# A change to a kernel

A Trainium2 kernel in Tile. Each change is traced through the code before it is run; then its result is given, and at the end why.

## The inputs

The reference program's inputs, by name, type and shape:

~~~text
L0_attn_x: float32 [32, 256, 128]
L0_attn_Wkqv: float32 [16, 128, 264]
L0_attn_bkqv: float32 [16, 264]
L0_attn_Wp: float32 [128, 128]
L0_attn_bp: float32 [128]
L0_ffn_gate_w: float32 [16, 128]
L0_ffn_e_bias: float32 [16]
L0_ffn_gate_proj: float32 [16, 64, 128]
L0_ffn_up_proj: float32 [16, 64, 128]
L0_ffn_down_proj: float32 [16, 128, 64]
L0_ffn_shared_gate_w: float32 [64, 128]
L0_ffn_shared_up_w: float32 [64, 128]
L0_ffn_shared_down_w: float32 [128, 64]
L1_attn_wq: float32 [128, 128]
L1_attn_wk: float32 [128, 128]
L1_attn_wv: float32 [128, 128]
L1_attn_wo: float32 [128, 128]
L1_ffn_w1: float32 [128, 512]
L1_ffn_b1: float32 [512]
L1_ffn_w2: float32 [512, 128]
L1_ffn_b2: float32 [128]
~~~

## The kernel

This version passes the check below. Parts that the changes do not touch are left out, as marked.

~~~python
import math
from contextlib import ExitStack
import concourse.bass as bass
import concourse.tile as tile
from concourse import mybir
from concourse._compat import with_exitstack
from concourse.masks import make_identity
F32 = mybir.dt.float32
BF16 = mybir.dt.bfloat16
AF = mybir.ActivationFunctionType
ALU = mybir.AluOpType
AX = mybir.AxisListType
PSUM = bass.MemoryType.PSUM
P = 128
B, N, D = 32, 256, 128
T = B * N
TG = 4
GT = TG * P
NG = T // GT
QUAD = 4
EPS = 1e-5
H = 16
DH = D // H
ROWS = 32
HG = P // ROWS
NHG = H // HG
# ... lines 27 to 32 left out
class Net:
    def __init__(self, ctx, tc, w, out):
        self.tc, self.nc, self.w, self.out = tc, tc.nc, w, out
        nc = self.nc
        self.const = const = ctx.enter_context(tc.tile_pool(name="const", bufs=1))
        self.ident = const.tile([P, P], F32, name="ident")
        make_identity(nc, self.ident)
        self.eps = const.tile([P, 1], F32, name="eps")
        nc.gpsimd.memset(self.eps, EPS)
        self.xg = []
        x = w["x"]
        for g in range(NG):
            t = const.tile([P, TG, D], F32, name=f"x{g}")
            eng = nc.sync if g % 2 == 0 else nc.gpsimd
            eng.dma_start(out=t, in_=x[g * GT : (g + 1) * GT, :].rearrange("(t p) d -> p t d", p=P))
            self.xg.append(t)
# ... lines 49 to 58 left out
    def stats(self, pool, quad):
        nc = self.nc
        n = QUAD * TG
        mv = pool.tile([P, n, 2], F32, tag="mv", name=f"mv{quad}")
        for i in range(n):
            st = pool.tile([P, nc.vector.BN_STATS_DIM], F32, tag="st", bufs=4, name=f"st{quad}_{i}")
            nc.vector.bn_stats(st, self.xg[quad * QUAD + i // TG][:, i % TG, :])
            nc.vector.bn_aggr(mv[:, i, :], st)
        rstd = pool.tile([P, n], F32, tag="rstd", name=f"rstd{quad}")
        nc.scalar.activation(rstd, mv[:, :, 1], AF.Sqrt, bias=self.eps)
        nc.vector.reciprocal(rstd, rstd)
        return mv, rstd
    def normed(self, pool, psum, tag, g, mv, rstd, bufs=2):
        nc = self.nc
        xn = pool.tile([P, TG, D], F32, tag="xn", bufs=2, name=f"xn{g}")
        for t in range(TG):
            i = (g % QUAD) * TG + t
            nc.vector.tensor_scalar(
                xn[:, t, :], self.xg[g][:, t, :], mv[:, i, 0:1], rstd[:, i : i + 1], ALU.subtract, ALU.mult
            )
        ps = psum.tile([P, GT], F32, tag=tag, name=f"xnT_ps{g}")
        for t in range(TG):
            nc.tensor.transpose(ps[:, t * P : (t + 1) * P], xn[:, t, :], self.ident)
        xT = pool.tile([P, GT], F32, tag="xT", bufs=bufs, name=f"xT{g}")
        nc.scalar.copy(xT, ps)
        return xT
    def add_transposed(self, pool, psum, tag, g, yT):
        nc = self.nc
        ps = psum.tile([P, TG, D], F32, tag=tag, name=f"y_ps{g}")
        for t in range(TG):
            nc.tensor.transpose(ps[:, t, :], yT[:, t * P : (t + 1) * P], self.ident)
        nc.vector.tensor_add(self.xg[g], ps, self.xg[g])
    def value_tiles(self, pool, n):
        nc = self.nc
        tiles = []
        for i in range(2):
            va = pool.tile([P, n, H, ROWS], F32, name=f"va{i}")
            nc.gpsimd.memset(va, 0.0)
            nc.gpsimd.memset(va[:, :, :, DH : DH + 1], 1.0)
            tiles.append(va)
        return tiles
    def causal_attention(self, prep):
        nc, tc = self.nc, self.tc
        scale = 1.0 / math.sqrt(D)
        with (
            tc.tile_pool(name="a0w", bufs=1) as wp,
            tc.tile_pool(name="a0", bufs=2) as pool,
            tc.tile_pool(name="a0ps", bufs=2, space=PSUM) as psum,
        ):
            w_v = wp.tile([P, D], F32, name="w_v")
            m_all = wp.tile([P, H, D], F32, name="m_all")
            m_bias = wp.tile([P, H], F32, name="m_bias")
            c_w = wp.tile([P, H], F32, name="c_w")
# ... lines 112 to 115 left out
            mask = wp.tile([P, N], F32, name="mask")
            nc.gpsimd.memset(mask, 0.0)
            nc.gpsimd.affine_select(
                out=mask, in_=mask, pattern=[[-1, N]], compare_op=ALU.is_ge,
                fill=MASKED, base=P, channel_multiplier=1,
            )
            vas = self.value_tiles(wp, TG)
            w_p = self.load(wp, "wp")
            halves = []
            for i in range(2):
                half = [
                    pool.tile([P, HG, N], F32, tag=t, bufs=3, name=f"{n}{i}").rearrange("p h (l d) -> p (h l) d", l=2)
                    for t, n in (("p1", "wq"), ("pa", "wk"))
                ]
                for h in range(0, H // 2, HG):
                    for x, n, eng in zip(half, ("wq", "wk"), (nc.scalar, nc.sync)):
                        o = i * H // 2 + h
                        eng.dma_start(out=x[:, h : h + HG], in_=self.w[n][:, o : o + HG])
                halves.append(half)
            bk, bq = self.load(wp, "bk"), self.load(wp, "bq")
            nc.scalar.dma_start(out=w_v, in_=self.w["wv"])
            vecs = psum.tile([P, 3, H], F32, tag="pj", name="vecs")
            for h in range(0, H, HG):
                wq, wk = (x[:, h % (H // 2) : h % (H // 2) + HG] for x in halves[h // (H // 2)])
                ps = psum.tile([P, HG, D], F32, tag="s", bufs=3, name=f"m_ps{h}")
                for j in range(HG):
                    nc.tensor.matmul(ps[:, j], wq[:, j], wk[:, j], start=True, stop=True)
                nc.scalar.copy(m_all[:, h : h + HG], ps)
            for h in range(H):
                wq, wk = (x[:, h % (H // 2)] for x in halves[h // (H // 2)])
                nc.tensor.matmul(vecs[:, 0, h : h + 1], wk, bq[:, h : h + 1], start=True, stop=True)
                nc.tensor.matmul(vecs[:, 1, h : h + 1], wq, bk[:, h : h + 1], start=True, stop=True)
            bb = wp.tile([P, H], F32, name="bb")
            nc.vector.tensor_mul(bb, bq, bk)
            nc.tensor.matmul(vecs[:, 2], ones, bb, start=True, stop=True)
# ... lines 151 to 187 stand in the diff
                hs = slice(hg * HG, (hg + 1) * HG)
                lo = pool.tile([P, 2, HG], F32, tag="lo", bufs=3, name=f"lo_{name}")
                p0 = pool.tile([P, HG, P], F32, tag="p0", bufs=3, name=f"p0_{name}")
                p1 = pool.tile([P, HG, N], F32, tag="p1", bufs=3, name=f"p1_{name}")
                def masked(out, x, m, accum):
                    nc.vector.tensor_tensor_reduce(
                        out=out, in0=x, in1=m, scale=-scale, scalar=3e38, op0=ALU.add, op1=ALU.min, accum_out=accum
                    )
                s0 = psum.tile([P, HG, P], F32, tag="s", bufs=3, name=f"s0_{name}")
                for j in range(HG):
# ... lines 198 to 203 stand in the diff
                        nc.tensor.matmul(
                            s[:, l], tT[:, j + l, o + P : o + N], xT[:, o : o + N], start=True, stop=True
# ... lines 206 to 233 stand in the diff
                va = G["va"]
                for _, _, i, pa, pb in pair:
                    for k in range(2):
                        for j in range(HG):
                            nc.tensor.matmul(
                                av[j * ROWS : (j + 1) * ROWS, i, k * P :], va[:, 2 * i + k, hg * HG + j, :],
# ... lines 240 to 248 stand in the diff
                        nc.tensor.transpose(
                            o_ps[:, hg * HG : (hg + 1) * HG, :].rearrange("p h r -> p (h r)"),
                            oT[:, hg, (2 * i + k) * P : (2 * i + k + 1) * P],
                            self.ident,
                        )
# ... lines 254 to 306 stand in the diff
        self.gate_w, self.e_bias = self.load(keep, "gate_w", nc.gpsimd), self.load_row(keep, "e_bias")
        self.before = {}
        for m in (NE, ng):
            self.before[m] = keep.tile([P, m, m], F32, name=f"before{m}")
            nc.gpsimd.memset(self.before[m], 1.0)
            nc.gpsimd.affine_select(
                out=self.before[m], in_=self.before[m], pattern=[[1, m], [-1, m]], compare_op=ALU.is_gt,
                fill=0.0, base=0, channel_multiplier=0,
            )
        self.xt = [dram.tile([P, GT], F32, name=f"xt{g}") for g in range(NG)]
        self.rows = [dram.tile([NE, GT], F32, name=f"rows{g}") for g in range(NG)]
# ... lines 318 to 320 left out
    def preparation(self, quad, pool, psum, tag):
        nc = self.nc
        n = QUAD * TG
        ng = NE // NPG
        groups = range(quad * QUAD, (quad + 1) * QUAD)
        def tile_of(name, shape):
            return pool.tile(shape, F32, tag=name, name=f"{name}{quad}")
        mv, rstd = tile_of("rmv", [P, n, 2]), tile_of("rrstd", [P, n])
        s, c = tile_of("score", [P, n, NE]), tile_of("choice", [P, n, NE])
        wt = tile_of("wt", [P, n, NE])
        def statistics(g):
            for t in range(TG):
                st = pool.tile([P, nc.vector.BN_STATS_DIM], F32, tag="rst", bufs=2, name=f"rst{g}_{t}")
                nc.vector.bn_stats(st, self.xg[g][:, t, :])
                nc.vector.bn_aggr(mv[:, (g % QUAD) * TG + t, :], st)
# ... lines 336 to 354 stand in the diff
                    logits[:, t, :], xT[:, t * P : (t + 1) * P], self.gate_w, start=True, stop=True
                )
            part = slice((g % QUAD) * TG, (g % QUAD + 1) * TG)
            nc.scalar.activation(s[:, part], logits, AF.Tanh, scale=0.5)
        def compare(part, x, m, out, name):
            k = part.stop - part.start
            a = x[:, part].unsqueeze(3).to_broadcast([P, k, m, m])
            b = x[:, part].unsqueeze(2).to_broadcast([P, k, m, m])
            gt = pool.tile([P, k, m, m], F32, tag=f"gt{m}", name=f"gt{name}")
            nc.vector.tensor_tensor(gt, b, a, ALU.is_gt)
# ... lines 365 to 369 left out
        def best_groups():
            nc.vector.tensor_scalar(s, s, 0.5, 0.5, ALU.mult, ALU.add)
            nc.vector.tensor_add(c, s, self.e_bias.unsqueeze(1).to_broadcast([P, n, NE]))
            c4 = c.rearrange("p n (g e) -> p (n g) e", e=NPG)
            hi, lo = tile_of("rhi", [P, n * ng, 2]), tile_of("rlo", [P, n * ng, 2])
            nc.vector.tensor_tensor(hi, c4[:, :, 0:2], c4[:, :, 2:4], ALU.max)
            nc.vector.tensor_tensor(lo, c4[:, :, 0:2], c4[:, :, 2:4], ALU.min)
# ... lines 377 to 379 left out
            nc.vector.tensor_tensor(lom, lo[:, :, 0:1], lo[:, :, 1:2], ALU.max)
# ... lines 381 to 389 left out
        def weights(g):
            part = slice((g % QUAD) * TG, (g % QUAD + 1) * TG)
            rank = pool.tile([P, n, NE], F32, tag="rank", name=f"rank{g}")
            compare(part, c, NE, rank, f"e{g}")
            w = wt[:, part]
            nc.vector.scalar_tensor_tensor(w, rank[:, part], TOP_K - 0.5, s[:, part], ALU.is_lt, ALU.mult)
            tot = pool.tile([P, TG, 1], F32, tag="tot", name=f"tot{g}")
            nc.vector.tensor_reduce(tot, w, AX.X, ALU.add)
            nc.vector.tensor_scalar(tot, tot, 1e-20, None, ALU.add)
            nc.vector.reciprocal(tot, tot)
            nc.vector.scalar_tensor_tensor(w, w, SCALING, tot.to_broadcast([P, TG, NE]), ALU.mult, ALU.mult)
        def turned(g):
            ps = psum.tile([NE, GT], F32, tag=tag, name=f"wT_ps{g}")
            for t in range(TG):
                nc.tensor.transpose(ps[:, t * P : (t + 1) * P], wt[:, (g % QUAD) * TG + t, :], self.ident)
            wT = pool.tile([NE, GT], F32, tag="wT", name=f"wT{g}")
            nc.scalar.copy(wT, ps)
            nc.sync.dma_start(out=self.rows[g], in_=wT)
# ... lines 408 to 415 stand in the diff
        self.xc = [dram.tile([P, GT], F32, name=f"xc{g}") for g in range(NG)]
        self.rv = keep.tile([P, NG, TG], F32, name="rv")
        self.ra = keep.tile([P, NG, TG, 2, H], F32, name="ra")
        self.ends = keep.tile([P, 2, NG], F32, name="ends")
        self.flag = keep.tile([1, 1], mybir.dt.int32, name="flag")
    def survey(self, pool, psum, g):
        nc = self.nc
        mv = pool.tile([P, TG, 2], F32, tag="smv", name=f"smv{g}")
        xn = pool.tile([P, TG, D], F32, tag="sxn", bufs=1, name=f"sxn{g}")
        for t in range(TG):
            st = pool.tile([P, nc.vector.BN_STATS_DIM], F32, tag="sst", bufs=4, name=f"sst{g}_{t}")
            nc.vector.bn_stats(st, self.xg[g][:, t, :])
            nc.vector.bn_aggr(mv[:, t, :], st)
            nc.gpsimd.tensor_scalar(xn[:, t, :], self.xg[g][:, t, :], mv[:, t, 0:1], None, ALU.subtract)
        rv = self.rv[:, g]
        nc.vector.tensor_scalar(rv, mv[:, :, 1], EPS, None, ALU.add)
        nc.vector.reciprocal(rv, rv)
        ps = psum.tile([P, GT], F32, tag="w", name=f"xc_ps{g}")
        for t in range(TG):
            nc.tensor.transpose(ps[:, t * P : (t + 1) * P], xn[:, t, :], self.ident)
        xc = pool.tile([P, GT], F32, tag="sxc", name=f"sxc{g}")
        nc.scalar.copy(xc, ps)
        nc.sync.dma_start(out=self.xc[g], in_=xc)
        n2 = pool.tile([P, TG, 2 * H], F32, tag="sn2", name=f"sn2_{g}")
        for i in range(2):
            qk = psum.tile([P, 2, 2 * D], F32, tag="w", name=f"sqk{g}_{i}")
# ... lines 442 to 446 left out
            sq = pool.tile([P, 2, 2 * D], F32, tag="ssq", bufs=1, name=f"ssq{g}_{i}")
            nc.scalar.activation(sq, qk, AF.Square)
            nc.vector.tensor_reduce(
                n2[:, 2 * i : 2 * i + 2], sq.rearrange("p t (h d) -> p t h d", d=DH), AX.X, ALU.add
# ... lines 451 to 455 left out
        nc.vector.tensor_scalar(ra, n2, -1.0, 1.0, ALU.mult, ALU.add)
        nc.vector.reciprocal(ra, ra)
    def survey_result(self, pool, psum):
# ... lines 459 to 466 left out
        ps = psum.tile([1, P], F32, tag="w", name="flag_ps")
        nc.tensor.transpose(ps, least, self.ident)
        nc.vector.tensor_reduce(self.flag, ps, AX.X, ALU.min)
    def experts(self, prep):
        nc, tc = self.nc, self.tc
        NCH = NE * INTER // P
        w_g, w_u, w_d, s_g, s_u, s_d = (self.w_e[n] for n in ("w_g", "w_u", "w_d", "s_g", "s_u", "s_d"))
        with (
            tc.tile_pool(name="mo", bufs=2) as pool,
            tc.tile_pool(name="mops", bufs=2, space=PSUM) as psum,
        ):
            def fetched(g):
                xT = pool.tile([P, GT], F32, tag="xT", bufs=3, name=f"bxT{g}")
                nc.sync.dma_start(out=xT, in_=self.xt[g])
                wb = pool.tile([P, NCH, GT], F32, tag="wb", bufs=3, name=f"wb{g}")
                rows = self.rows[g].rearrange("(c e) t -> e c t", e=2)
                for c in range(0, NCH, 1 if g == 0 else NCH):
                    cs = slice(c, c + 1 if g == 0 else NCH)
                    for e in range(2):
                        nc.sync.dma_start(
                            out=wb[e * INTER : (e + 1) * INTER, cs], in_=rows[e, cs].partition_broadcast(INTER)
                        )
                return xT, wb
            pieces = self.preparation(NG // QUAD - 1, prep, psum, "w")
            ready = fetched(0)
            for g in range(NG):
                xT, wb = ready
                y_ps = psum.tile([P, GT], F32, tag="y", name=f"y_ps{g}")
                for c in range(NCH + 1):
                    if c == 1 and g + 1 < NG:
# ... lines 497 to 502 left out
                    g_ps = psum.tile([P, GT], F32, tag="g", name=f"g_ps{g}_{c}")
                    nc.tensor.matmul(g_ps[:m, :], wg, xT, start=True, stop=True)
                    u_ps = psum.tile([P, GT], F32, tag="u", name=f"u_ps{g}_{c}")
                    nc.tensor.matmul(u_ps[:m, :], wu, xT, start=True, stop=True)
                    act = pool.tile([P, GT], F32, tag="act", bufs=3, name=f"act{g}_{c}")
# ... lines 508 to 512 left out
                    if c % 2 == 1 and pieces:
                        pieces.pop(0)()
                yT = pool.tile([P, GT], F32, tag="yT", name=f"yT{g}")
                nc.scalar.copy(yT, y_ps)
# ... lines 517 to 519 left out
    def queue_after(self, ins, last):
        if last is not None:
            self.tc.add_manual_dep(
                ins.ins, last.ins.name,
# ... lines 524 to 527 left out
    def hyperbolic_attention(self):
# ... lines 529 to 533 left out
        with (
            tc.tile_pool(name="a1w", bufs=1) as wp,
            tc.tile_pool(name="a1", bufs=2) as pool,
            tc.tile_pool(name="a1ps", bufs=2, space=PSUM) as psum,
        ):
            w_qkv, w_o = self.load(wp, "w_qkv"), self.load(wp, "w_o")
            nc.vector.tensor_scalar(w_qkv[:, D : 2 * D], w_qkv[:, D : 2 * D], -4.0, None, ALU.mult)
            vas = []
            for i in range(3):
                va = wp.tile([P, 2, H, ROWS], F32, name=f"va{i}")
                nc.gpsimd.memset(va, 0.0)
                nc.gpsimd.memset(va[:, :, :, DH : DH + 1], 1.0)
                vas.append(va)
# ... lines 547 to 555 left out
            nc.vector.reduce_sum(
                row_of[:, 0:HG], self.ident.rearrange("p (h r) -> p h r", h=HG)[:, :, PART:USED], axis=AX.X
            )
            nc.vector.reduce_sum(only_b, row_of[:, 0:HG], axis=AX.X)
            nc.vector.tensor_scalar(only_a, only_b, -1.0, 1.0, ALU.mult, ALU.add)
            def front(b, xT):
                o = (b % 2) * N
                qk = psum.tile([P, 2, 2, D], F32, tag="m", name=f"qk{b}")
                v_ps = psum.tile([P, 2, D], F32, tag="m", name=f"v1_ps{b}")
                for t in range(2):
                    xt = xT[:, o + t * P : o + (t + 1) * P]
                    nc.tensor.matmul(qk[:, t, :, :], xt, w_qkv[:, 0 : 2 * D], start=True, stop=True)
                    nc.tensor.matmul(v_ps[:, t, :], xt, w_qkv[:, 2 * D :], start=True, stop=True)
                va = vas[b % 3]
                heads = qk.rearrange("p t s (h d) -> p t s h d", h=H)
                nc.vector.tensor_scalar(
                    qa[:, :, :, 0:DH], heads[:, :, 0], LIMIT, -LIMIT, ALU.min, ALU.max
                )
                nc.vector.tensor_scalar(
                    ka[:, :, :, 0:DH], heads[:, :, 1], 4 * LIMIT, -4 * LIMIT, ALU.min, ALU.max
                )
                nc.scalar.copy(va[:, :, :, 0:DH], v_ps.rearrange("p t (h d) -> p t h d", h=H))
                sq = pool.tile([P, 2, 2, H, DH], F32, tag="sq", bufs=1, name=f"sq{b}")
                for s, x in enumerate((qa, ka)):
                    nc.gpsimd.tensor_mul(sq[:, s], x[:, :, :, 0:DH], x[:, :, :, 0:DH])
                n2 = pool.tile([P, 2, 2, H], F32, tag="n2", bufs=1, name=f"n2_{b}")
                nc.vector.tensor_reduce(n2, sq, AX.X, ALU.add)
                nc.gpsimd.tensor_scalar(n2[:, 1], n2[:, 1], 1.0 / 16, None, ALU.mult)
                a = pool.tile([P, 2, 2, H], F32, tag="a", bufs=1, name=f"a{b}")
                pairs = [x.rearrange("p s t (g k i) -> p (s t g) k i", k=2, i=2) for x in (a, n2)]
                for k in range(2):
                    nc.gpsimd.tensor_scalar(
                        pairs[0][:, :, k], pairs[1][:, :, 1 - k], -1.0, 1.0, ALU.mult, ALU.add
                    )
                r = pool.tile([P, 2, 2, H], F32, tag="r", bufs=1, name=f"r{b}")
                nc.gpsimd.tensor_scalar(r, a, 0.0, 1e-19, ALU.is_equal, ALU.mult)
                nc.gpsimd.tensor_add(r, r, a)
                nc.vector.reciprocal(r, r)
# ... lines 594 to 598 left out
                nc.gpsimd.tensor_scalar(qa[:, :, :, 11:12], col(r, 0), -1.0, 0.0, ALU.mult, ALU.max)
                nc.gpsimd.tensor_scalar(qa[:, :, :, 12:13], col(a, 0), 0.0, FAR, ALU.is_ge, ALU.mult)
# ... lines 601 to 606 left out
            def turn(b):
                qA = pool.tile([P, NHG, N], F32, tag="qA", name=f"qA{b}")
                qB = pool.tile([P, NHG, N], F32, tag="qB", name=f"qB{b}")
                kT = pool.tile([P, NHG, N], F32, tag="kT", name=f"kT1_{b}")
                for x in (ka, qa):
                    for hg in range(0, NHG, 2):
                        ps = psum.tile([P, 2, N], F32, tag="m", name=f"T1_ps{b}_{hg}")
                        for j in range(2):
                            for t in range(2):
                                nc.tensor.transpose(
                                    ps[:, j, t * P : (t + 1) * P],
                                    x[:, t, (hg + j) * HG : (hg + j + 1) * HG, :].rearrange("p h r -> p (h r)"),
                                    self.ident,
                                )
                        if x is ka:
                            nc.vector.tensor_copy(kT[:, hg : hg + 2], ps)
                        else:
                            nc.scalar.mul(qA[:, hg : hg + 2], ps, only_a)
                            if hg:
                                nc.vector.tensor_scalar(qB[:, hg : hg + 2], ps, only_b, None, ALU.mult)
                            else:
                                nc.scalar.mul(qB[:, hg : hg + 2], ps, only_b)
                return qA, qB, kT
            def pair(b, hg, j, rows_of, tt):
# ... lines 631 to 652 left out
            def mix(b, hg, c, va, oT):
                av = psum.tile([P, N], F32, tag="m", name=f"av1_{b}_{hg}")
                for kc in range(2):
                    for j in range(HG):
                        nc.tensor.matmul(
                            av[j * ROWS : (j + 1) * ROWS, :], va[:, kc, hg * HG + j, :], c[:, j, kc, :],
                            start=kc == 0, stop=kc == 1,
                        )
                if hg % 2:
                    nc.vector.tensor_copy(oT[:, hg, :], av)
                else:
                    nc.scalar.copy(oT[:, hg, :], av)
            def merge(b, oT):
                g, t0 = b // 2, b % 2 * 2
                sa = pool.tile([P, 2, H, DH], F32, tag="sa", name=f"sa1_{b}")
# ... lines 668 to 678 left out
                sT_ps = psum.tile([P, N], F32, tag="m", name=f"sT1_ps{b}")
# ... lines 680 to 683 left out
                sT = pool.tile([P, N], F32, tag="sT", name=f"sT1_{b}")
                nc.scalar.copy(sT, sT_ps)
                pr = psum.tile([P, 2, D], F32, tag="m", name=f"pr1_{b}")
# ... lines 687 to 691 left out
            def statistics(quad):
                nonlocal acts
                n = QUAD * TG
                mv = pool.tile([P, n, 2], F32, tag="mv", name=f"mv{quad}")
                for i in range(n):
                    st = pool.tile([P, nc.vector.BN_STATS_DIM], F32, tag="st", bufs=4, name=f"st{quad}_{i}")
                    nc.vector.bn_stats(st, self.xg[quad * QUAD + i // TG][:, i % TG, :])
                    nc.vector.bn_aggr(mv[:, i, :], st)
                rstd = pool.tile([P, n], F32, tag="rstd", name=f"rstd{quad}")
                acts = self.queue_after(nc.scalar.activation(rstd, mv[:, :, 1], AF.Sqrt, bias=self.eps), acts)
                nc.vector.reciprocal(rstd, rstd)
                return mv, rstd
# ... lines 704 to 709 left out
            stat = statistics(0)
            va_of = {0: begin(0)}
            rows_of = turn(0)
            last = None
            for b in range(B + 1):
                tts, vs = [], []
                if b + 1 < B and (b + 1) % (2 * QUAD) == 0:
                    stat = statistics((b + 1) // (2 * QUAD))
                if last:
# ... lines 719 to 727 left out
                    oT = pool.tile([P, NHG, N], F32, tag="oT", bufs=1, name=f"oT1_{b - 1}")
# ... lines 729 to 748 left out
                if b < B:
                    last = (tts, vs)
                    rows_of = next_rows if b + 1 < B else None
    def far_attention(self):
        nc, tc = self.nc, self.tc
        w_qkv, w_o = self.w_qkv, self.w_o
        with (
            tc.tile_pool(name="a2w", bufs=1) as wp,
            tc.tile_pool(name="a2", bufs=2) as pool,
            tc.tile_pool(name="a2ps", bufs=2, space=PSUM) as psum,
        ):
            vas = []
            for i in range(3):
                va = wp.tile([P, 2, H, ROWS], F32, name=f"fva{i}")
# ... lines 763 to 769 left out
            rstd = wp.tile([P, NG, TG], F32, name="frstd")
# ... lines 771 to 805 left out
            def values(b):
                g, ts = chunks(b)
                v_ps = psum.tile([P, 2, D], F32, tag="m", name=f"fv_ps{b}")
                for t in range(2):
                    i = ts.start + t
                    nc.tensor.matmul(
                        v_ps[:, t], xcs[g][:, i * P : (i + 1) * P], w_qkv[:, 2 * D :], start=True, stop=True
                    )
                def scaled_values():
                    for t in range(2):
                        nc.scalar.mul(
                            vas[b % 3][:, t, :, 0:DH], v_ps[:, t].rearrange("p (h d) -> p h d", h=H),
                            rstd[:, g, ts.start + t : ts.start + t + 1],
                        )
                return scaled_values
            def turned(b, x, hg):
                ps = psum.tile([P, 2, N], F32, tag="m", name=f"fT_ps{b}_{hg}")
                for j in range(2):
                    for t in range(2):
                        nc.tensor.transpose(
                            ps[:, j, t * P : (t + 1) * P],
                            x[:, t, (hg + j) * HG : (hg + j + 1) * HG, :].rearrange("p h r -> p (h r)"),
                            self.ident,
                        )
                return ps
            def row_tiles(b):
                return [pool.tile([P, NHG, N], F32, tag=t, name=f"f{t}{b}") for t in ("qT", "kT")]
            def scores(b, hg, rows_of):
                qT, kT = rows_of
                tiles = [psum.tile([P, 2, 2, N], F32, tag="sc", bufs=3, name=f"fs{b}_{hg}_{i}") for i in range(2)]
                for kc in range(2):
                    for j in range(HG):
                        rows = slice(j * ROWS, (j + 1) * ROWS)
                        nc.tensor.matmul(
                            tiles[j // 2][:, j % 2, kc], kT[rows, hg, kc * P : (kc + 1) * P], qT[rows, hg],
                            start=True, stop=True,
                        )
                return tiles
# ... lines 844 to 847 left out
            def mixed(b, hg, c):
                av = psum.tile([P, N], F32, tag="m", name=f"fav{b}_{hg}")
                va = vas[b % 3]
# ... lines 851 to 857 left out
            def outputs(b, k, sa):
# ... lines 859 to 865 left out
                def divided():
                    rs = pool.tile([P, H, 1], F32, tag="rs", name=f"frs{b}_{k}")
                    nc.vector.reciprocal(rs, o_ps[:, :, DH : DH + 1])
                    nc.vector.tensor_mul(sa[:, k], o_ps[:, :, 0:DH], rs.to_broadcast([P, H, DH]))
# ... lines 870 to 877 left out
            def projected(b, sT):
                g, ts = chunks(b)
                pr = psum.tile([P, 2, D], F32, tag="m", name=f"fpr{b}")
                for k in range(2):
                    nc.tensor.matmul(pr[:, k, :], sT[:, k * P : (k + 1) * P], w_o, start=True, stop=True)
                x = self.xg[g][:, ts, :]
                return lambda: nc.vector.tensor_add(x, pr, x)
# ... lines 885 to 903 left out
            def run():
# ... lines 905 to 914 left out
                for b in range(B + 2):
# ... lines 916 to 920 left out
                        oTs[pv[2]] = pool.tile([P, NHG, N], F32, tag="oT", name=f"foT{pv[2]}")
                    if pp:
                        sa = pool.tile([P, 2, H, DH], F32, tag="sa", name=f"fsa{pp[2]}")
                        sT = pool.tile([P, N], F32, tag="sT", name=f"fsT{pp[2]}")
                    if b % 2 == 0 and b + 2 < B:
                        centred(b // 2 + 1)
                    def first(s):
                        if now:
                            tts.append(pool.tile([P, HG, 2, N], F32, tag="tt", bufs=6, name=f"ft{b}_{s}"))
                            vs.append(pool.tile([P, HG, 2, N], F32, tag="v", bufs=7, name=f"fv{b}_{s}"))
                            clamped(tiles[0], tts[s], vs[s], 0)
                    def second(s):
                        nonlocal tiles
                        if now:
                            old = tiles
                            if s + 1 < NHG:
                                tiles = scores(b, s + 1, rows_of)
                            elif ahead is not None:
                                tiles = scores(ahead, 0, next_rows)
                            clamped(old[1], tts[s], vs[s], 1)
# ... lines 941 to 1006 left out
    def feed_forward(self):
        nc, tc = self.nc, self.tc
        NCH = WIDTH // P
        with (
            tc.tile_pool(name="ffw", bufs=1) as wp,
            tc.tile_pool(name="ff", bufs=2) as pool,
            tc.tile_pool(name="ffps", bufs=2, space=PSUM) as psum,
        ):
            w1, b1, w2, b2 = (self.load(wp, n) for n in ("w1", "b1", "w2", "b2"))
            for g in range(NG):
                if g % QUAD == 0:
                    mv, rstd = self.stats(pool, g // QUAD)
                xT = self.normed(pool, psum, "m", g, mv, rstd)
# ... lines 1020 to 1035 left out
def tile_net(ctx: ExitStack, tc: tile.TileContext, w: dict[str, bass.AP], out: bass.AP):
    net = Net(ctx, tc, w, out)
    with (
        tc.tile_pool(name="keep", bufs=1) as keep,
        tc.tile_pool(name="keepdr", bufs=1, space=bass.MemoryType.DRAM) as dram,
    ):
        with tc.tile_pool(name="ew", bufs=1) as ew, tc.tile_pool(name="prep", bufs=1) as prep:
# ... lines 1043 to 1097 left out
~~~

## The check

Each version is built for the chip and then run in the instruction-level simulator with its race detector on. The run must end, and the outputs must be finite and agree with the reference within bounds. A version can fail by a data race, a semaphore race, a deadlock, NaN or inf, wrong values, a read of memory that it has not written, or a refusal by the build. The simulator fills memory that was never written with NaN and refuses most reads of bytes that still belong to an earlier tile. Tile gives a tile its slot at its first write; tiles of one tag take their slots in the order in which the code first writes them, while other ready work may be reordered; a deadlock over slots is found when the kernel is built.

## Change 1, to the kernel above

~~~diff
--- before.py
+++ after.py
@@ -151,37 +151,67 @@
             nc.vector.tensor_copy(m_bias, vecs[:, 0])
             nc.vector.tensor_copy(c_w, vecs[:, 1])
             nc.vector.tensor_copy(c_0, vecs[:, 2])
-            def group(g):
-                xT = self.normed(pool, psum, "pj", g, *stat)
+            stat = {}
+            def statistics(g):
+                q = g // QUAD
+                if q not in stat:
+                    stat[q] = [
+                        pool.tile([P, QUAD * TG] + x, F32, tag=n, name=f"{n}{q}") for n, x in (("mv", [2]), ("rstd", []))
+                    ]
+                for t in range(TG):
+                    st = pool.tile([P, nc.vector.BN_STATS_DIM], F32, tag="st", bufs=4, name=f"st{g}_{t}")
+                    nc.vector.bn_stats(st, self.xg[g][:, t, :])
+                    nc.vector.bn_aggr(stat[q][0][:, (g % QUAD) * TG + t, :], st)
+            def deviations(q):
+                mv, rstd = stat[q]
+                nc.scalar.activation(rstd, mv[:, :, 1], AF.Sqrt, bias=self.eps)
+                nc.vector.reciprocal(rstd, rstd)
+            def normed(g):
+                mv, rstd = stat[g // QUAD]
+                xn = pool.tile([P, TG, D], F32, tag="xn", bufs=2, name=f"xn{g}")
+                for t in range(TG):
+                    i = (g % QUAD) * TG + t
+                    nc.vector.tensor_scalar(
+                        xn[:, t, :], self.xg[g][:, t, :], mv[:, i, 0:1], rstd[:, i : i + 1], ALU.subtract, ALU.mult
+                    )
                 nc.gpsimd.tensor_add(
                     self.xg[g], self.xg[g], bp.unsqueeze(1).to_broadcast([P, TG, D])
                 )
+                oT = pool.tile([P, NHG, GT], F32, tag="oT", name=f"oT{g}")
+                groups[g] = {"g": g, "xn": xn, "va": vas[g % 2], "oT": oT}
+            def tokens(g):
+                ps = psum.tile([P, GT], F32, tag="pj", name=f"xnT_ps{g}")
+                for t in range(TG):
+                    nc.tensor.transpose(ps[:, t * P : (t + 1) * P], groups[g]["xn"][:, t, :], self.ident)
+                xT = groups[g]["xT"] = pool.tile([P, GT], F32, tag="xT", name=f"xT{g}")
+                nc.scalar.copy(xT, ps)
+            def values(g):
+                G = groups[g]
                 v_ps = psum.tile([P, TG, D], F32, tag="pj", name=f"v_ps{g}")
-                c_ps = psum.tile([P, TG, H], F32, tag="pj", name=f"c_ps{g}")
                 for t in range(TG):
-                    xt = xT[:, t * P : (t + 1) * P]
-                    nc.tensor.matmul(v_ps[:, t, :], xt, w_v, start=True, stop=True)
-                    nc.tensor.matmul(c_ps[:, t, :], xt, c_w, start=True, stop=True)
-                va = vas[g % 2]
+                    nc.tensor.matmul(v_ps[:, t, :], G["xT"][:, t * P : (t + 1) * P], w_v, start=True, stop=True)
                 nc.vector.tensor_add(
-                    va[:, :, :, 0:DH],
+                    G["va"][:, :, :, 0:DH],
                     v_ps.rearrange("p t (h d) -> p t h d", h=H),
                     bv.rearrange("p (h d) -> p h d", h=H).unsqueeze(1).to_broadcast([P, TG, H, DH]),
                 )
-                cs = pool.tile([P, TG, H], F32, tag="cs", name=f"cs{g}")
+            def constants(g):
+                G = groups[g]
+                c_ps = psum.tile([P, TG, H], F32, tag="pj", name=f"c_ps{g}")
+                for t in range(TG):
+                    nc.tensor.matmul(c_ps[:, t, :], G["xT"][:, t * P : (t + 1) * P], c_w, start=True, stop=True)
+                cs = G["cs"] = pool.tile([P, TG, H], F32, tag="cs", name=f"cs{g}")
                 nc.vector.tensor_add(cs, c_ps, c_0.unsqueeze(1).to_broadcast([P, TG, H]))
                 nc.vector.tensor_scalar(cs, cs, scale, None, ALU.mult)
-                oT = pool.tile([P, NHG, GT], F32, tag="oT", name=f"oT{g}")
-                return {"g": g, "xT": xT, "va": va, "cs": cs, "oT": oT}
-            def queries(G, hg):
-                tT = pool.tile([P, HG, GT], F32, tag="tT", bufs=3, name=f"tT{G['g']}_{hg}")
-                for j in range(HG):
+            def queries(G, hg, js):
+                if js[0] == 0:
+                    tTs[G["g"], hg] = pool.tile([P, HG, GT], F32, tag="tT", bufs=3, name=f"tT{G['g']}_{hg}")
+                for j in js:
                     h = hg * HG + j
                     ps = psum.tile([P, GT], F32, tag="pj", name=f"t_ps{G['g']}_{h}")
                     nc.tensor.matmul(ps, m_all[:, h], G["xT"], start=True, stop=True)
-                    nc.scalar.activation(tT[:, j], ps, AF.Identity, bias=m_bias[:, h : h + 1])
-                return tT
-            def scores(G, hg, i, tT):
+                    nc.scalar.activation(tTs[G["g"], hg][:, j], ps, AF.Identity, bias=m_bias[:, h : h + 1])
+            def scores(G, hg, i, tT, between):
                 name = f"{G['g']}_{hg}_{i}"
                 o = i * N
                 xT = G["xT"]
@@ -198,6 +228,7 @@
                     nc.tensor.matmul(s0[:, j], tT[:, j, o : o + P], xT[:, o : o + P], start=True, stop=True)
                 for j in range(HG):
                     masked(p0[:, j], s0[:, j], mask[:, P:], lo[:, 0, j : j + 1])
+                between[0]()
                 for j in range(0, HG, 2):
                     s = psum.tile([P, 2, N], F32, tag="s", bufs=3, name=f"s1_{name}_{j}")
                     for l in range(2):
@@ -206,28 +237,32 @@
                         )
                     for l in range(2):
                         masked(p1[:, j + l], s[:, l], mask, lo[:, 1, j + l : j + l + 1])
+                    between[1 + j // 2]()
                 cs = G["cs"][:, 2 * i : 2 * i + 2, hs]
                 nc.vector.tensor_sub(lo, lo, cs)
                 nc.vector.tensor_add(lo, lo, cs)
-                for j in range(HG):
-                    nc.scalar.activation(p0[:, j], p0[:, j], AF.Exp, bias=lo[:, 0, j : j + 1], scale=-1.0)
-                for j in range(HG):
-                    nc.scalar.activation(p1[:, j], p1[:, j], AF.Exp, bias=lo[:, 1, j : j + 1], scale=-1.0)
+                for j in range(0, HG, 2):
+                    for p, c in ((p0, 0), (p1, 1)):
+                        for l in (j, j + 1):
+                            nc.scalar.activation(
+                                p[:, l], p[:, l], AF.Exp, bias=lo[:, c, l : l + 1], scale=-1.0
+                            )
                 return p0, p1
             def turn(name, p0, p1):
                 pa = pool.tile([P, HG, N], F32, tag="pa", bufs=3, name=f"pa_{name}")
                 pb = pool.tile([P, HG, P], F32, tag="pb", bufs=3, name=f"pb_{name}")
-                for j in range(0, HG, 2):
+                def first(j, copy):
                     ps = psum.tile([P, 2, N], F32, tag="pT", name=f"pa_ps_{name}_{j}")
                     for l in range(2):
                         nc.tensor.transpose(ps[:, l, 0:P], p0[:, j + l], self.ident)
                         nc.tensor.transpose(ps[:, l, P:], p1[:, j + l, 0:P], self.ident)
-                    (nc.scalar.copy if j else nc.vector.tensor_copy)(pa[:, j : j + 2], ps)
-                ps = psum.tile([P, HG, P], F32, tag="pT", name=f"pb_ps_{name}")
-                for j in range(HG):
-                    nc.tensor.transpose(ps[:, j], p1[:, j, P:], self.ident)
-                nc.vector.tensor_copy(pb, ps)
-                return pa, pb
+                    copy(pa[:, j : j + 2], ps)
+                def second():
+                    ps = psum.tile([P, HG, P], F32, tag="pT", name=f"pb_ps_{name}")
+                    for j in range(HG):
+                        nc.tensor.transpose(ps[:, j], p1[:, j, P:], self.ident)
+                    nc.vector.tensor_copy(pb, ps)
+                return (pa, pb), (lambda: first(0, nc.vector.tensor_copy), lambda: first(2, nc.scalar.copy), second)
             def mix(pair):
                 G, hg = pair[0][:2]
                 av = psum.tile([P, 2, N], F32, tag="av", bufs=1, name=f"av{G['g']}_{hg}")
@@ -240,9 +275,9 @@
                                 pb[:, j] if k else pa[:, j], start=k == 0, stop=k == 1,
                             )
                 nc.scalar.copy(G["oT"][:, hg], av.rearrange("p i n -> p (i n)"))
-            def merge(G, i):
+            def divided(G, i):
                 g, oT = G["g"], G["oT"]
-                sa = pool.tile([P, 2, H, DH], F32, tag="sa", name=f"sa{g}_{i}")
+                sa = G["sa", i] = pool.tile([P, 2, H, DH], F32, tag="sa", name=f"sa{g}_{i}")
                 for k in range(2):
                     o_ps = psum.tile([P, H, ROWS], F32, tag="pj", name=f"o_ps{g}_{i}_{k}")
                     for hg in range(NHG):
@@ -254,53 +289,86 @@
                     rs = pool.tile([P, H, 1], F32, tag="rs", name=f"rs{g}_{i}_{k}")
                     nc.vector.reciprocal(rs, o_ps[:, :, DH : DH + 1])
                     nc.vector.tensor_mul(sa[:, k], o_ps[:, :, 0:DH], rs.to_broadcast([P, H, DH]))
-                sT_ps = psum.tile([P, N], F32, tag="pj", name=f"sT_ps{g}_{i}")
-                for k in range(2):
-                    nc.tensor.transpose(
-                        sT_ps[:, k * P : (k + 1) * P], sa[:, k].rearrange("p h d -> p (h d)"), self.ident
-                    )
-                sT = pool.tile([P, N], F32, tag="sT", name=f"sT{g}_{i}")
+            def turned_back(G):
+                sT_ps = psum.tile([P, GT], F32, tag="pj", name=f"sT_ps{G['g']}")
+                for i in range(2):
+                    for k in range(2):
+                        nc.tensor.transpose(
+                            sT_ps[:, (2 * i + k) * P : (2 * i + k + 1) * P],
+                            G["sa", i][:, k].rearrange("p h d -> p (h d)"), self.ident,
+                        )
+                sT = G["sT"] = pool.tile([P, GT], F32, tag="sT", bufs=1, name=f"sT{G['g']}")
                 nc.scalar.copy(sT, sT_ps)
-                pr = psum.tile([P, 2, D], F32, tag="pj", name=f"pr{g}_{i}")
-                for k in range(2):
-                    nc.tensor.matmul(pr[:, k, :], sT[:, k * P : (k + 1) * P], w_p, start=True, stop=True)
-                x = self.xg[g][:, 2 * i : 2 * i + 2, :]
+            def projected(G):
+                pr = psum.tile([P, TG, D], F32, tag="pj", name=f"pr{G['g']}")
+                for t in range(TG):
+                    nc.tensor.matmul(pr[:, t, :], G["sT"][:, t * P : (t + 1) * P], w_p, start=True, stop=True)
+                x = self.xg[G["g"]]
                 nc.vector.tensor_add(x, pr, x)
-            stat = self.stats(pool, 0)
             units = [(g, hg, i) for g in range(NG) for hg in range(NHG) for i in range(2)]
-            groups, tTs = {0: group(0)}, {}
-            tTs[0, 0] = queries(groups[0], 0)
-            turned, scored, pieces = [], None, []
-            for n in range(len(units) + 2):
+            per = NHG * 2
+            last = len(units)
+            groups, tTs, pieces, pair = {}, {}, [], []
+            at = [[] for _ in range(last + 2)]
+            for g in range(1, NG):
+                for f, n in ((normed, 7), (tokens, 6), (values, 4), (constants, 2)):
+                    at[g * per - n].append(lambda f=f, g=g: f(g))
+            for g in range(QUAD, NG):
+                at[g // QUAD * QUAD * per - 12 + g % QUAD].append(lambda g=g: statistics(g))
+            for q in range(1, NG // QUAD):
+                at[q * QUAD * per - 8].append(lambda q=q: deviations(q))
+            for g in range(NG - 1):
+                n = (g + 1) * per
+                at[n + 2].append(lambda g=g: divided(groups[g], 0))
+                at[n + 4].append(lambda g=g: divided(groups[g], 1))
+                at[n + 6].append(lambda g=g: turned_back(groups[g]))
+                at[n + 8].append(lambda g=g: projected(groups[g]))
+                if (g + 1) % QUAD == 0:
+                    at[n + 8].append(lambda g=g: pieces.extend(self.preparation(g // QUAD, prep, psum, "pj")))
+            def step(n, scored):
+                later = units[n + 2] if n + 2 < last else None
+                if later:
+                    queries(groups[later[0]], later[1], (2 * later[2], 2 * later[2] + 1))
+                half, between = None, (lambda: None,) * 3
+                if scored:
+                    G, hg, i, p0, p1 = scored
+                    turned, between = turn(f"{G['g']}_{hg}_{i}", p0, p1)
+                    half = (G, hg, i, *turned)
+                new = None
+                if n < last:
+                    g, hg, i = units[n]
+                    new = (groups[g], hg, i, *scores(groups[g], hg, i, tTs[g, hg], between))
+                else:
+                    for f in between:
+                        f()
+                if len(pair) == 2:
+                    mix(pair)
+                    pair.clear()
+                if half:
+                    pair.append(half)
+                for f in at[n]:
+                    f()
                 if pieces:
                     pieces.pop(0)()
-                later = units[n + 4] if n + 4 < len(units) else None
-                if later and later[1:] == (0, 0):
-                    if later[0] % QUAD == 0:
-                        stat = self.stats(pool, later[0] // QUAD)
-                    groups[later[0]] = group(later[0])
-                new, half = None, None
-                if n < len(units):
-                    g, hg, i = units[n]
-                    new = (groups[g], hg, i, *scores(groups[g], hg, i, tTs[g, hg]))
-                if scored:
-                    G, hg, i, p0, p1 = scored
-                    half = (G, hg, i, *turn(f"{G['g']}_{hg}_{i}", p0, p1))
-                later = units[n + 2] if n + 2 < len(units) else None
-                if later and later[2] == 0:
-                    tTs[later[:2]] = queries(groups[later[0]], later[1])
-                if len(turned) == 2:
-                    mix(turned)
-                    if turned[0][1] == NHG - 1:
-                        for i in range(2):
-                            merge(turned[0][0], i)
-                        g = turned[0][0]["g"]
-                        if (g + 1) % QUAD == 0 and g + 1 < NG:
-                            pieces += self.preparation(g // QUAD, prep, psum, "pj")
-                    turned = []
-                if half:
-                    turned.append(half)
-                scored = new
+                return new
+            for g in range(QUAD):
+                statistics(g)
+            deviations(0)
+            normed(0)
+            tokens(0)
+            for js in ((0, 1), (2, 3)):
+                queries(groups[0], 0, js)
+            values(0)
+            constants(0)
+            scored = None
+            with tc.manual_schedule(engines={mybir.EngineType.PE}):
+                for n in range(last + 2):
+                    scored = step(n, scored)
+            G = groups[NG - 1]
+            for i in range(2):
+                divided(G, i)
+            turned_back(G)
+            projected(G)
     def routing_tiles(self, keep, dram):
         nc = self.nc
         ng = NE // NPG
@@ -336,19 +404,23 @@
         def deviations():
             nc.scalar.activation(rstd, mv[:, :, 1], AF.Sqrt, bias=self.eps)
             nc.vector.reciprocal(rstd, rstd)
-        def scored(g):
-            xn = pool.tile([P, TG, D], F32, tag="rxn", name=f"rxn{g}")
+        parts = {}
+        def normed(g):
+            xn = parts["xn"] = pool.tile([P, TG, D], F32, tag="rxn", name=f"rxn{g}")
             for t in range(TG):
                 i = (g % QUAD) * TG + t
                 nc.gpsimd.tensor_scalar(
                     xn[:, t, :], self.xg[g][:, t, :], mv[:, i, 0:1], rstd[:, i : i + 1], ALU.subtract, ALU.mult
                 )
+        def tokens(g):
             ps = psum.tile([P, GT], F32, tag=tag, name=f"rxT_ps{g}")
             for t in range(TG):
-                nc.tensor.transpose(ps[:, t * P : (t + 1) * P], xn[:, t, :], self.ident)
-            xT = pool.tile([P, GT], F32, tag="rxT", name=f"rxT{g}")
+                nc.tensor.transpose(ps[:, t * P : (t + 1) * P], parts["xn"][:, t, :], self.ident)
+            xT = parts["xT"] = pool.tile([P, GT], F32, tag="rxT", name=f"rxT{g}")
             nc.scalar.copy(xT, ps)
             nc.sync.dma_start(out=self.xt[g], in_=xT)
+        def scored(g):
+            xT = parts["xT"]
             logits = psum.tile([P, TG, NE], F32, tag=tag, name=f"logits{g}")
             for t in range(TG):
                 nc.tensor.matmul(
@@ -408,8 +480,9 @@
         def each(f):
             return [lambda g=g: f(g) for g in groups]
         return [
-            *each(statistics), deviations, *each(scored), best_groups,
-            *(f for g in groups for f in ((lambda g=g: weights(g)), (lambda g=g: turned(g)))),
+            *each(statistics), deviations,
+            *(lambda f=f, g=g: f(g) for g in groups for f in (normed, tokens, scored)), best_groups,
+            *(lambda f=f, g=g: f(g) for g in groups for f in (weights, turned)),
         ]
     def survey_tiles(self, keep, dram):
         self.w_qkv, self.w_o = self.load(keep, "w_qkv", self.nc.sync), self.load(keep, "w_o", self.nc.sync)
~~~

### Trace

1. Hunks in order.
 - Hunk 1 replaces `group`/`self.stats` with `statistics`, `deviations`, `normed`, `tokens`, `values` and `constants`. Tags are mv, rstd, st, xn, xT, oT, cs and PSUM pj. `queries` now fills half of a tT tile per call, and `scores` gets `between`.
 - Hunk 2 calls `between[0]` after the s0 reads.
 - Hunk 3 calls `between[1 + j // 2]`, reorders the Exp activations and splits `turn` into three closures on tag pT.
 - Hunk 4 renames the first half of merge to `divided`.
 - Hunk 5 widens sT to `[P, GT]` with bufs=1, makes pr `[P, TG, D]`, adds the `at` table and `step`, and runs the loop under `tc.manual_schedule` for PE.
 - Hunk 6 splits the preparation's `scored` into `normed`, `tokens` and `scored` through `parts`.
 - Hunk 7 lists the new pieces.

2. Constants: T = 8192, GT = 512, NG = 16, NHG = 4, so `per` = 8, `last` = 128 and `at` has 130 lists. `range(last + 2)` gives steps 0 to 129. The largest index written is `at[n + 8]` with g = 14: n = 120, index 128. The smallest is `at[1]`. Negative indices would wrap silently, but statistics for g = 4 go to 32-12 = 20, so none occurs.

3. Is each group product written before its reader? For group g: normed at 8g-7, tokens at 8g-6, values at 8g-4, constants at 8g-2.
 - Queries in step n serve `units[n + 2]`, so xT of g is first read at 8g-2, four steps after tokens.
 - cs is read at 8g, after constants at the end of step 8g-2.
 - va of g is first read by mix at 8g+3.
 - Group 0 gets all of these before the loop.
 
 Middle case g = 4: statistics(4..7) at 20 to 23, deviations(1) at 24, normed(4) at 25, so all 16 columns of mv exist when Sqrt reads `mv[:, :, 1]`. normed(5) runs at 33. The bias add on xg[g] comes after statistics(g), so the statistics see the old x. Closed by the `at` offsets.

4. Could scores read an unwritten half of tT? Before the loop, `for js in ((0, 1), (2, 3))` fills (0,0). Step 0 serves units[2] = (0,1,0) with js (0,1), step 1 serves (0,1,1) with (2,3), and step 2 scores (0,1,0) with all four j written. The same spacing holds at the end: step 125 serves unit 127, which is (15,3,1), and step 126 scores unit 126. A tT tile lives from u-2 to u+1, so at most two overlap in three slots.

5. With PE held in program order, a slot wait can only become a cycle if a tile's first write needs an access that stands later in the code. Each PSUM tag is checked for that.
 - pj (2 slots): every tile in `queries`, `values`, `constants`, `tokens`, `divided`, `turned_back`, `projected` and the preparation pieces is evacuated before the next one, apart from v_ps or logits, which are likewise read at once.
 - s (3): s0 is read by `masked` before `between[0]()`, and each s1 before its own between call.
 - pT (2): `first` and `second` each end with a copy.
 - av (1): copied at the end of mix.
 
 PSUM remains 2 + 3 + 2 + 1 = 8 banks, with sT_ps and pr each at 512 fp32, exactly one bank.

6. SBUF slots under the same test.
 - pa and pb (3 slots) are the tightest. Unit u (even) is turned in step u+1, u+1 in step u+2, and in step u+3 unit u+2 is turned inside scores, before `mix(pair)`. Three tiles are live, u, u+1 and u+2. Unit u+3 is turned in step u+4, after the mix. It fits exactly.
 - p0 and p1 (3): written at n, last read at n+1. The wq/wk halves that share p1 and pa have their last reads in the vecs matmuls, before the loop.
 - xT (2): g is read through 8g+7, and g+2 is written at 8g+10.
 - oT (2): g is read through 8(g+1)+4 = 8g+12, and g+2 is first written at 8g+19.
 - sa (2): two per group, turned back at 8(g+1)+6, with the next first written at 8(g+1)+10.
 - sT (1): written at offset +6, read at +8, rewritten at +14.
 - mv/rstd (2): quad q is read through 32q+17, and q+2 begins at 32q+52.
 - xn, cs and st are shorter. sT bytes: 2 KiB once instead of 1 KiB twice, so there is no growth.

7. Is va overwritten too early? values(g) at 8g-4 writes `vas[g % 2]`. Group g-2's last unit 8(g-1)-1 is scored there, turned at 8(g-1) and mixed at 8(g-1)+1 = 8g-7. The overwrite comes three steps later in program order, and Tile draws the WAR edge.

8. The tail. Step 127 scores unit 127. Step 128 takes the else branch, runs all three closures and appends the second half. In step 129 `len(pair) == 2` mixes (15,3), with scored None and the dummy between. After the loop come divided(15, 0), divided(15, 1), turned_back and projected, with sT(14) last read in step 128. `half` is built before `g, hg, i = units[n]` rebinds hg and i, so mix gets the right indices.

9. Are all preparation pieces popped before the pool closes? A list holds 4 statistics + 1 + 12 + 1 + 8 = 26. Extensions come at g = 3, 7, 11: steps 40, 72, 104, after projected of the same g in the same list, so every residual is in place. One pop per step, starting in the extending step: 40 to 65, 72 to 97, 104 to 129. The last piece falls on step 129, the final step. Nothing is dropped.

10. The last quad in `experts` has 26 pieces instead of 18, popped at odd c. INTER is 64 because `wb[e * INTER ...]` covers 128 partitions with two e, so NCH = NE/2. NE's value is in lines left out. With NE = 8 there are two pops per g. If the fetch at c == 1 of g = 11 is fetched(12), 22 are done by then, and turned(12) is piece 20. At g = 12, 24 are done and turned(13) is 22. At g = 13 all 26 are done. A larger NE is easier. With NE = 4, one pop per g would not have finished even 18 in 16 groups. The exact fetch line is not shown.

11. `parts` is shared across groups, but the order is normed, tokens, scored for each g, so each read finds its own group's tile. With prep bufs=1, rxn's next first write follows the transposes that read it. The lambdas bind `f=f, g=g`, so no late binding occurs.

12. Operands and reordering. The `pr` and `sT_ps` matmuls each start and stop in disjoint columns. The PSUM page says a start clears bits, not data, so finished neighbours in the bank stay. The Exp reorder touches the same p0/p1 and lo columns after the two lo updates. GpSimd touches only SBUF (bias add, the preparation's normed). `manual_schedule` and `EngineType.PE` do not appear in the printed passing code, which leaves open how they behave here. That is the residual risk.

13. Weighing: no printed line leads to a fault. The riskiest new accesses are the pa slots (closed by `mix` in step u+3 before the turn in u+4) and the 26 pieces ending at step 129 (closed by `range(last + 2)`). If something fails, a build deadlock under the fixed PE order is likeliest. The forecast is a pass.

Verdict before the run: it passes the check (chance of passing: 85 in 100).

### Result

The version passed the check.

## Why change 1 passed

A near version read memory that it had not written, or went out of bounds:

~~~text
RuntimeError: Attempt to read data for psum tensor av15_3_10970 (id: 1266) accessed memory that's potentially conflicting with
  - av15_2_10904 (line 268, id: 1260)
~~~

From that version to this one:

~~~diff
--- before.py
+++ after.py
@@ -333,5 +333,6 @@
                 if scored:
                     G, hg, i, p0, p1 = scored
-                    half, between = turn(f"{G['g']}_{hg}_{i}", p0, p1)
+                    turned, between = turn(f"{G['g']}_{hg}_{i}", p0, p1)
+                    half = (G, hg, i, *turned)
                 new = None
                 if n < last:
@@ -345,5 +346,5 @@
                     pair.clear()
                 if half:
-                    pair.append((G, hg, i, *half))
+                    pair.append(half)
                 for f in at[n]:
                     f()
@@ -361,5 +362,5 @@
             constants(0)
             scored = None
-            if True:
+            with tc.manual_schedule(engines={mybir.EngineType.PE}):
                 for n in range(last + 2):
                     scored = step(n, scored)
~~~

`half = (G, hg, i, *turned)` fixes a unit's head group and its index `i` before `g, hg, i = units[n]` rebinds `hg` and `i` in `step`. Here that tuple then goes unchanged into `pair.append(half)`.

The near version built the tuple at `pair.append((G, hg, i, *half))`, after the rebinding. In step 127, unit 126, which is (15, 3, 0), was turned while `units[127]` is (15, 3, 1), so it was stored with i = 1. In step 128 nothing is rebound, and unit 127 kept its own i = 1. `mix` in step 129 therefore wrote `av[..., 1, ...]` twice and `av[..., 0, ...]` never. `nc.scalar.copy(G["oT"][:, hg], av...)` then read the half that still belonged to the preceding tile of tag `av`, which has `bufs=1`. The message names exactly that pair, `av15_3` and `av15_2`.

In earlier pairs the two i were swapped: both halves were written, each from its own half of va (`va[:, 2 * i + k]`) but with the other unit's probabilities. That leads to wrong values, not run to the comparison.

In the kernel before the change, `G, hg, i, p0, p1 = scored` stood after `g, hg, i = units[n]`, which protected the tuple. The rebinding comes from the code; the refusal of another tile's bytes from the message. The `manual_schedule` line also differs between the two versions, but it changes no index and so does not explain the unwritten half.

On a chip. No chip run of this version is shown, and a pass in the simulator leaves that open.

The trace in hindsight. The forecast was right. Step 8 decided it: "`half` is built before `g, hg, i = units[n]` rebinds hg and i". It also traced steps 127 to 129, where the near version broke.

Step 3 is false in "xT of g is first read at 8g-2, four steps after tokens": `values` reads `G["xT"]` at 8g-4, two steps after `tokens` at 8g-6. The order still holds.

Step 10 rested on NE, INTER and the fetch line, which are left out. Step 5 took it that `manual_schedule` holds PE in program order, and step 12 left its behaviour open; the pass shows that this build accepts it without a deadlock over slots, and that the preparation of the last quad is in time in the simulator.

To carry over. When a software-pipelined loop body handles two units at once and reuses the same index names for both, check that each unit's indices are stored before the next unpacking rebinds them. Run the last trips by hand, where the rebinding is skipped and a half of the output tile can stay unwritten.
